# Vector-engine share of the attention exponential rewritten on integer bit fields, with both engines' exponentials scaled by eight

A Trainium2 kernel in raw Bass, reviewed for correctness before it was run.

## The reference

~~~python
import numpy as np
import jax
import jax.numpy as jnp
def _softmax(x, axis=-1):
    return jax.nn.softmax(x, axis=axis)
def _gelu(x):
    return jax.nn.gelu(x, approximate=True)
def _silu(x):
    return jax.nn.silu(x)
def _sigmoid(x):
    return jax.nn.sigmoid(x)
def _layernorm(x, axis=-1, eps=1e-05):
    m = jnp.mean(x, axis=axis, keepdims=True)
    v = jnp.var(x, axis=axis, keepdims=True)
    return (x - m) / jnp.sqrt(v + eps)
def _scatter_add(tgt, idx, src, axis=0):
    return tgt.at[idx].add(src)
def _segment_sum(src, seg, n):
    return jax.ops.segment_sum(src, seg, n)
kernel_name = 'mk_adaln_d1_jaxref_r4_7e2388'
def setup_inputs(seed: int=0):
    np.random.seed(seed)
    _w = jnp.asarray
    def _L0_attn_setup():
        import jax, jax.numpy as jnp
        import numpy as np
        EMBED_DIM = 256
        NUM_HEADS = 16
        DEPTH = 12
        HEAD_DIM = EMBED_DIM // NUM_HEADS // 2
        LAMBDA_INIT = float(0.8 - 0.6 * np.exp(-0.3 * DEPTH))
        B, T = (2, 512)
        key = jax.random.key(seed)
        ks = jax.random.split(key, 10)
        s = 0.02
        return {'query': jax.random.normal(ks[0], (B, T, EMBED_DIM), jnp.float32), 'Wq': jax.random.normal(ks[1], (EMBED_DIM, EMBED_DIM), jnp.float32) * s, 'Wk': jax.random.normal(ks[2], (EMBED_DIM, EMBED_DIM), jnp.float32) * s, 'Wv': jax.random.normal(ks[3], (EMBED_DIM, EMBED_DIM), jnp.float32) * s, 'Wo': jax.random.normal(ks[4], (EMBED_DIM, EMBED_DIM), jnp.float32) * s, 'lambda_q1': jax.random.normal(ks[5], (HEAD_DIM,), jnp.float32) * 0.1, 'lambda_k1': jax.random.normal(ks[6], (HEAD_DIM,), jnp.float32) * 0.1, 'lambda_q2': jax.random.normal(ks[7], (HEAD_DIM,), jnp.float32) * 0.1, 'lambda_k2': jax.random.normal(ks[8], (HEAD_DIM,), jnp.float32) * 0.1, 'subln_w': jnp.ones((2 * HEAD_DIM,), jnp.float32)}
    _L0_attn_in = _L0_attn_setup()
    def _L0_ffn_setup():
        import jax, jax.numpy as jnp
        import numpy as np
        EPS = 1e-05
        @jax.custom_vjp
        def ste_quantize(w):
            scale = jnp.maximum(jnp.mean(jnp.abs(w)), EPS)
            return jnp.clip(jnp.round(w / scale), -1.0, 1.0)
        def _ste_fwd(w):
            return (ste_quantize(w), None)
        def _ste_bwd(_, g):
            return (g,)
        ste_quantize.defvjp(_ste_fwd, _ste_bwd)
        key = jax.random.key(seed)
        k1, k2 = jax.random.split(key)
        x = jax.random.normal(k1, (8, 2048, 256), dtype=jnp.float32)
        weight = jax.random.normal(k2, (256, 256), dtype=jnp.float32) * 0.02
        return {'x': x, 'weight': weight}
    _L0_ffn_in = _L0_ffn_setup()
    _L0_c = _w((lambda *s: np.random.randn(*s).astype(np.float32) * 0.05)(4, 256))
    _L0_wmod = _w((lambda *s: np.random.randn(*s).astype(np.float32) * 0.05)(256, 6 * 256) * 256 ** (-0.5))
    _d = {'L0_attn_query': _L0_attn_in['query'], 'L0_attn_Wq': _L0_attn_in['Wq'], 'L0_attn_Wk': _L0_attn_in['Wk'], 'L0_attn_Wv': _L0_attn_in['Wv'], 'L0_attn_Wo': _L0_attn_in['Wo'], 'L0_attn_lambda_q1': _L0_attn_in['lambda_q1'], 'L0_attn_lambda_k1': _L0_attn_in['lambda_k1'], 'L0_attn_lambda_q2': _L0_attn_in['lambda_q2'], 'L0_attn_lambda_k2': _L0_attn_in['lambda_k2'], 'L0_attn_subln_w': _L0_attn_in['subln_w'], 'L0_ffn_weight': _L0_ffn_in['weight'], 'L0_c': _L0_c, 'L0_wmod': _L0_wmod}
    _x0 = _d['L0_attn_query']
    _d['L0_attn_query'] = jax.random.normal(jax.random.fold_in(jax.random.key(seed), 1), (4, 2048, 256), dtype=_x0.dtype)
    del _x0
    return _d
def reference(L0_attn_query, L0_attn_Wq, L0_attn_Wk, L0_attn_Wv, L0_attn_Wo, L0_attn_lambda_q1, L0_attn_lambda_k1, L0_attn_lambda_q2, L0_attn_lambda_k2, L0_attn_subln_w, L0_ffn_weight, L0_c, L0_wmod):
    def _L0_attn_ref(query, Wq, Wk, Wv, Wo, lambda_q1, lambda_k1, lambda_q2, lambda_k2, subln_w):
        import jax, jax.numpy as jnp
        import numpy as np
        EMBED_DIM = 256
        NUM_HEADS = 16
        DEPTH = 12
        HEAD_DIM = EMBED_DIM // NUM_HEADS // 2
        LAMBDA_INIT = float(0.8 - 0.6 * np.exp(-0.3 * DEPTH))
        B, T = (2, 512)
        Bsz, Tt, E = query.shape
        H, hd = (NUM_HEADS, HEAD_DIM)
        scaling = hd ** (-0.5)
        q = jnp.einsum('bte,fe->btf', query, Wq).reshape(Bsz, Tt, 2 * H, hd).transpose(0, 2, 1, 3)
        k = jnp.einsum('bse,fe->bsf', query, Wk).reshape(Bsz, Tt, 2 * H, hd).transpose(0, 2, 1, 3)
        v = jnp.einsum('bse,fe->bsf', query, Wv).reshape(Bsz, Tt, H, 2 * hd).transpose(0, 2, 1, 3)
        q = q * scaling
        scores = jnp.einsum('bhtd,bhsd->bhts', q, k)
        attn_w = jax.nn.softmax(scores.astype(jnp.float32), axis=-1).astype(q.dtype)
        lam1 = jnp.exp(jnp.sum(lambda_q1 * lambda_k1))
        lam2 = jnp.exp(jnp.sum(lambda_q2 * lambda_k2))
        lam = lam1 - lam2 + LAMBDA_INIT
        aw = attn_w.reshape(Bsz, H, 2, Tt, Tt)
        aw = aw[:, :, 0] - lam * aw[:, :, 1]
        attn = jnp.einsum('bhts,bhsd->bhtd', aw, v)
        x32 = attn.astype(jnp.float32)
        normed = (x32 * jax.lax.rsqrt(jnp.mean(x32 * x32, axis=-1, keepdims=True) + 1e-05)).astype(attn.dtype)
        attn = normed * subln_w
        attn = attn * (1.0 - LAMBDA_INIT)
        out = attn.transpose(0, 2, 1, 3).reshape(Bsz, Tt, H * 2 * hd)
        return jnp.einsum('bte,fe->btf', out, Wo)
    def _L0_ffn_ref(x, weight):
        import jax, jax.numpy as jnp
        import numpy as np
        EPS = 1e-05
        @jax.custom_vjp
        def ste_quantize(w):
            scale = jnp.maximum(jnp.mean(jnp.abs(w)), EPS)
            return jnp.clip(jnp.round(w / scale), -1.0, 1.0)
        def _ste_fwd(w):
            return (ste_quantize(w), None)
        def _ste_bwd(_, g):
            return (g,)
        ste_quantize.defvjp(_ste_fwd, _ste_bwd)
        w_ternary = ste_quantize(weight)
        scale = jnp.maximum(jnp.mean(jnp.abs(weight)), EPS)
        return jnp.einsum('bsi,oi->bso', x, w_ternary * scale)
    x = L0_attn_query
    mod = (_silu(L0_c) @ L0_wmod).reshape(L0_c.shape[0], 6, 1, -1)
    sa, ca, ga, sb, cb, gb = (mod[:, 0], mod[:, 1], mod[:, 2], mod[:, 3], mod[:, 4], mod[:, 5])
    ga = (2 * (ga >= 0) - 1) * jnp.maximum(jnp.abs(ga), 0.25)
    gb = (2 * (gb >= 0) - 1) * jnp.maximum(jnp.abs(gb), 0.25)
    h = _layernorm(x, axis=-1) * (1 + ca) + sa
    x = x + ga * _L0_attn_ref(h, L0_attn_Wq, L0_attn_Wk, L0_attn_Wv, L0_attn_Wo, L0_attn_lambda_q1, L0_attn_lambda_k1, L0_attn_lambda_q2, L0_attn_lambda_k2, L0_attn_subln_w)
    h = _layernorm(x, axis=-1) * (1 + cb) + sb
    x = x + gb * _L0_ffn_ref(h, L0_ffn_weight)
    return x
_drawn_inputs = setup_inputs
def setup_inputs(seed=0):
    import zlib
    import numpy as np
    out = dict(_drawn_inputs(seed))
    spreads = {'L0_attn_subln_w': (1.0, 0.6)}
    factors = {'L0_attn_Wq': 4.673,
     'L0_attn_Wk': 4.588,
     'L0_attn_Wv': 4.17,
     'L0_attn_Wo': 4.221,
     'L0_attn_lambda_q1': 8.0,
     'L0_attn_lambda_k1': 8.0,
     'L0_attn_lambda_q2': 8.0,
     'L0_attn_lambda_k2': 8.0}
    for name, (base, spread) in spreads.items():
        noise = np.random.default_rng([zlib.crc32(name.encode()), seed]).standard_normal(out[name].shape)
        drawn = base * np.exp(spread * noise) if base else spread * noise
        out[name] = jnp.asarray(drawn.astype(out[name].dtype))
    for name, factor in factors.items():
        out[name] = (out[name] * factor).astype(out[name].dtype)
    return out
~~~

## The kernel before

This version passed the check below.

Parts that the change does not touch are left out, as marked.

~~~python
from contextlib import ExitStack
import numpy as np
import concourse.bass as bass
from concourse import mybir
ALU = mybir.AluOpType
ACT = mybir.ActivationFunctionType
AX = mybir.AxisListType
F32 = mybir.dt.float32
BF16 = mybir.dt.bfloat16
F16 = mybir.dt.float16
P = 128
POLY = [-2.135305643081665, 4.020981311798096, 4.626499652862549, -0.9490653276443481]
SHIFT = 1.2185084819793701
LEAD = 1.3595123291015625
BIAS = (126.0 + LEAD) / 4.0 - 64.0
ROUND = 1.5 * 2.0 ** 21
QUARTER_LOG2E = float(np.log2(np.e) / 4.0)
EXP_LOW = -87.0
UNIT = 8.0
SQUARE = UNIT * UNIT
SQUARE_PAIR = float(np.array([SQUARE, SQUARE], np.float16).view(np.float32)[0])
def wait_alone(eng, sem, value, passed):
    eng.wait_ge(sem, value)
    eng.sem_inc(passed, 1)
class Chain:
    def __init__(self, eng, sem, start, passed=None):
        self.eng, self.sem, self.start, self.count, self.passed = eng, sem, start, 0, passed
# ... lines 28 to 33 left out
def adaln_diff_attention(nc, x, wqT, wkT, wvT, woT, lq1, lk1, lq2, lk2, subln, wfT, cT, wmod, out):
    B, T, E = x.shape
    HD = lq1.shape[0]
    VD = 2 * HD
    NH = E // VD
    NS = 2 * NH
    NG = NS // 4
    CH = 512
    NC = T // CH
    NB = T // P
    BPC = CH // P
    EC = E // P
    HEADS = 4
    WIDE = 3
    RING = 2
    PRING = 7
    OPEN = 4
    BEHIND = 2
    SPARE = 3
    APART = 3
    LONG = 6
    NORMED = 8
    THREE, TWO, OVER, EARLY = 1335, 910, 500, 6
    ROOM_THREE, ROOM_TWO, LEAD_THREE, LEAD_TWO, GROUP, PIECE = 1008, 583, 606, 181, 998, 430
    VW = 32
    PARTS = 2
    UNITS = NC * NB
    BODY = 2 * UNITS
    SEGS = 2 * NC
    GP = NG // 2
    assert GP == NC
    ROWS = 3
    ROW_RUNS = [(0, 2), (2, 1)]
    KQ = HD * ROWS
    KS_ROWS = KQ + 1
    assert KS_ROWS <= 32
    FIRST_TILES = (2, 3, 0, 1)
    BOX = NC + 1
    HEADROOM = 20.0
    MAX_SLACK = 80.0
    MAX_SIZE = 256.0
    LAMBDA_INIT = float(0.8 - 0.6 * np.exp(-0.3 * 12))
    SCALING = float(np.float32(HD ** -0.5))
    EPS = 1e-5
    A_STEPS, E_STEPS = 8, 6
    PIECES = 4
    HALF = NB // 2
    M_BLOCKS = 3
    M_BOUNDS = -(-NB // M_BLOCKS)
    FIRST_BANKS = (0, 1, 4, 5, 2, 3, 4)
    M_STEPS = M_BOUNDS + NC + 1
    FIRST_MADE = [0, 1, 2, 3, M_BOUNDS + 1, 4, 5] + [M_BOUNDS] + [M_BOUNDS + 1 + k for k in range(1, NC)]
    CRIT = M_BOUNDS
    LAST = B * GP - 1
    ALL_SEGS = B * GP * SEGS
    def close(first):
        return [first + p for p in range(PIECES)]
    def part(p):
        return [p // 2 * NB + u for u in ((5, 6, 7, 8) if p % 2 else (0, 1, 2, 3))]
    A_TURN = [part(p) for p in range(7)] + [close(3 * NB + 7)]
    E_TURN = [close(3 * NB + 13), close(4 * NB + 3), part(10), close(5 * NB + 7), part(12), close(6 * NB + 14)]
    A_FIRST = [(2, 3, 4, 6, 8, 10, 12, 13), (0, 1, 2, 4, 6, 8, 10, 12)]
    M_TURN = [4 * NB + 13, 4 * NB + 14, 4 * NB + 15, 5 * NB + 12, 5 * NB + 13, 5 * NB + 14] + [6 * NB + 8 + k for k in range(NC + 1)]
    LATE = LAST - 1
    E_LATE = [[2 * NG // 2 + 2 + 8 * tc + d for d in (0, 1, 3, 4, 5, 6)] for tc in range(NC - 1)]
    E_LAST = {4 * SEGS - 2: close(BODY - NB), 4 * SEGS - 1: close(BODY - NB + 5)}
# ... lines 100 to 103 left out
    def steps_of(body):
# ... lines 105 to 119 left out
        else:
            for tc, places in enumerate(E_LATE):
                for i, p in enumerate(places):
# ... lines 123 to 125 left out
                    elif LATE + p // (2 * SEGS) == body:
                        put("e", b * NC + tc, [()] * i + [part(p % (2 * SEGS))])
        if turn:
            for i, u in enumerate(M_TURN):
                assert u not in at, (body, "m", i, u)
                at[u] = ("m", b + 1, i, PIECES - 1)
        return at
    S_LINKS, S_BOTH, E_LINKS = 4, 2, 2
    SEG_PAIRS = ALL_SEGS // 2
    D_UNITS = ((4, 6), (8, 10))
    D_AT = (14, 15)
    D_LINKS = 6
    def shared(k):
        b, gp, seg = k // (GP * SEGS), k // SEGS % GP, k % SEGS
        turn = gp == GP - 1 and b < B - 1
        if k in (0, ALL_SEGS - 1):
            return 0
        if turn and seg >= 3:
            return {3: 1, 5: 1, 7: 1}.get(seg, 0)
        light = {("a", 0): 1, ("a", 1): 1, ("a", 6): 2, ("a", 7): 2, ("e", 0): 2, ("e", 2): 1, ("e", 3): 1, ("e", 4): 2, ("e", 5): 2}
        steps = {step[0:3:2] for u, step in steps_of(k // SEGS).items() if u // NB == seg}
        normed = norm_at(k // SEGS) // NB == seg and k // SEGS + 1 < (B - 1) * GP
        return 2 if sum(light.get(step, 3) for step in steps) <= 5 and not normed else 1
    SHARED = [shared(k) for k in range(ALL_SEGS)]
    SHARES = [sum(SHARED[:k]) for k in range(ALL_SEGS + 1)]
    SEG_BANKS = NB * HEADS
    BATCH_BANKS = GP * SEGS * SEG_BANKS
    BATCH_SLOTS = -(-BATCH_BANKS // WIDE)
    BATCH_UNITS = GP * BODY
    ALL_SLOTS = B * BATCH_SLOTS
# ... lines 156 to 175 left out
    D_BANKS = [bank_id(k, u, j) for k in range(ALL_SEGS) for places in d_places(k) for u, j in places]
    D_ORDER = {n: i for i, n in enumerate(D_BANKS)}
# ... lines 178 to 187 left out
    KEY_ORDER = [[key_order(k, j) for j in range(HEADS)] for k in range(ALL_SEGS)]
    def group_banks(g):
        return [bank_id(g // NB, KEY_ORDER[g // NB][j][g % NB], j) for j in range(HEADS)]
    NEEDS = [max(slot_of(n) for n in group_banks(g) if n not in D_ORDER) if any(n not in D_ORDER for n in group_banks(g)) else 0
             for g in range(ALL_SEGS * NB)]
    LAST_USE = {}
# ... lines 194 to 225 left out
                    closed = s
            lead = min(lead, LEAD_TWO if mixed else LEAD_THREE)
            groups_at.append(made)
            steps_at.append(done)
        return groups_at, steps_at, closed_at, g
    GROUPS_AT, STEPS_AT, CLOSED_AT, GROUPS_LEFT = schedule()
    GROUP_SLOT = {g: s for s, made in enumerate(GROUPS_AT) for g in made}
    def groups_behind(b):
        return [g for made in GROUPS_AT[b * BATCH_SLOTS:(b + 1) * BATCH_SLOTS] for g in made if g < b * (GP * SEGS * NB)]
    SHARE_COST = (695, 1230, 695, 1225, 1225, 1225, 1225)
    STARTS = [0]
    for s in range(ALL_SLOTS):
        STARTS.append(STARTS[-1] + (TWO if any(n in D_ORDER for n in slot_banks(s)) else THREE))
    def evacuation(s, kind, i):
        return 815 if kind == "a" and i < 2 or kind == "e" and i in (2, 3) else 850 if kind == "m" else 700
    def first_slot(kind, job, i, start):
        return next((s for s in range(start, ALL_SLOTS) if any(step == (kind, job, i, 0) for step in STEPS_AT[s])), ALL_SLOTS)
    def order_of(b):
        order, later, clock, before = [], [], 0, b * BATCH_UNITS - 1
        def put(entry, cost):
            nonlocal clock
            order.append(entry)
            clock += cost
            if entry[0] == "sums" and (entry[1] % 2 or entry[1] == ALL_SEGS - 2):
                later.append((slot_of((entry[1] + 1) * SEG_BANKS) + 12, clock + 3300, 900, ("norms", entry[1])))
            elif entry[0] == "read" and D_ORDER[entry[1]] % 2:
                share = D_ORDER[entry[1]] // 2
                due = GROUP_SLOT.get(next(g for g in range(entry[1] // SEG_BANKS * NB, ALL_SEGS * NB) if entry[1] in group_banks(g)), ALL_SLOTS)
                later.extend((due, 0, SHARE_COST[part], ("share", share, part)) for part in range(7))
            elif entry[0] == "evacuate" and entry[1] == "a" and 2 <= entry[3] < 6:
                later.append((ALL_SLOTS, 0, 1400 if entry[3] < 4 else 2040, ("bounds", entry[2], entry[3] - 2)))
            elif entry[0] == "evacuate" and entry[1] == "e" and entry[3] == 1:
                due = first_slot("e", entry[2], 2, entry[4])
                later.append((due - EARLY, 0, 2300, ("e_stats", entry[2])))
            elif entry[0] == "e_stats":
                due = first_slot("e", entry[1], 2, 0)
                later.append((due - 2, clock + 1300, 1400, ("e_apply", entry[1])))
            elif entry[0] == "a_stats":
                later.append((first_slot("a", entry[1], 0, 0), clock + 1300, 1400, ("a_apply", entry[1])))
        def fill(until, slot):
            while later:
                later.sort(key=lambda task: task[0])
                shares = [task for task in later if task[3][0] == "share"]
                heads = [task for task in later if task not in shares or task is shares[0]]
                ready = [task for task in heads if task[0] <= slot] or [task for task in heads if task[1] <= clock and clock + task[2] <= until + OVER]
# ... lines 271 to 322 left out
    LAST_JOB = (B - 1) * NC
    FINAL = B * NC - 1
    LAST_BANKS = (2, 3, 0, 1)
    LAST_TURN = 4
    Q = CH // 2
# ... lines 328 to 332 left out
    M_LINKS = 2 + 4 + M_BOUNDS + 1
    ROW_LOADS = 2 * HEADS
    GROUP_LOADS = ROW_LOADS + 1 + 1
    CHUNK_LOADS = ROW_LOADS + 1
# ... lines 337 to 342 left out
    EXACT_LOADS = (NG + 1) * ROW_LOADS + NC + 1
    A_STORES = 4 * len(ROW_RUNS) + 1
    DMA = 16
    q_scr = nc.dram_tensor("q_scr", [B, E, ROWS, T], F16, kind="Internal").ap()
    k_scr = nc.dram_tensor("k_scr", [B, E, ROWS, T], F16, kind="Internal").ap()
    v_scr = nc.dram_tensor("v_scr", [B, NG, P, NB, 2 * VW], F32, kind="Internal").ap()
    m_scr = nc.dram_tensor("m_scr", [B, NS, T], F16, kind="Internal").ap()
    attn_scr = nc.dram_tensor("attn_scr", [B, E, T], F32, kind="Internal").ap()
    mod_scr = nc.dram_tensor("mod_scr", [B, 2, E], F32, kind="Internal").ap()
    with ExitStack() as ctx:
        def sb(name, shape, dt=F32):
            return ctx.enter_context(nc.sbuf_tensor(name, shape, dt))
        def sem(name):
            return ctx.enter_context(nc.semaphore(name))
        ident = sb("ident", [P, P])
        ident_h = sb("ident_h", [P, P], F16)
        ones = sb("ones", [P, P])
        neg_half = sb("neg_half", [P, 16])
        wq, wk, wv, wo, wf = (sb(f"w_{n}", [P, EC, E]) for n in ("q", "k", "v", "o", "f"))
        wmod_sb = sb("wmod_sb", [P, EC, 6 * E])
        c_sb = sb("c_sb", [P, EC, B])
        c_exp = sb("c_exp", [P, EC, B])
        silu = sb("silu", [P, EC, B])
        cols_sb = sb("cols_sb", [P, 4, EC, B])
        gates = sb("gates", [P, 4, E])
        mod_sb, gate_abs, gate_sign = gates[0:B, 0:2, :], gates[0:B, 2, :], gates[0:B, 3, :]
        w_sum = sb("w_sum", [P, 1])
        w_scale = sb("w_scale", [P, 1])
# ... lines 371 to 445 left out
        ps = ctx.enter_context(nc.psum_tensor("ps", [P, 8, 512], F32))
# ... lines 447 to 456 left out
        def half_bank(h):
            return (pv, aux)[h][:, h * Q:(h + 1) * Q]
        def score_bank(n):
            return slot_of(n) % RING * WIDE + place_in(n)
        def probs_of(n):
            if n in D_ORDER:
                block, half = divmod(D_ORDER[n] - 2 * SHARES[n // SEG_BANKS], 2)
                return d_probs[:, block, half, :]
            return probs[:, slot_of(n) % PRING, place_in(n), :]
        def exps_of(s):
            places = [place_in(n) for n in slot_banks(s) if n not in D_ORDER]
            return slice(places[0], places[-1] + 1, 2 if places == [0, 2] else 1)
        sp_passed, pool_passed, pe_passed, dve_passed = (sem(f"{e}_passed") for e in ("sp", "pool", "pe", "dve"))
        consts_set = sem("consts_set")
        c_loaded = sem("c_loaded")
        wmod_rest_loaded = sem("wmod_rest_loaded")
        small_loaded = sem("small_loaded")
        qkv_loaded = sem("qkv_loaded")
        out_loaded = sem("out_loaded")
        cols_product = sem("cols_product")
        cols_done = sem("cols_done")
        late_product = sem("late_product")
        p_turned = sem("p_turned")
        p_turned_read = sem("p_turned_read")
# ... lines 481 to 565 left out
        def _(sp):
# ... lines 567 to 789 left out
            last_store(2, 1, 4)
            last_store(3, 1, 5)
            sp.wait_ge(e_stored, B * NC * DMA)
            sp.wait_ge(last_stored, 3 * DMA)
        @block.gpsimd
        def _(pool):
            def clear(tile, word):
                nc.gpsimd.memset(tile[:, :].bitcast(F32), word).then_inc(consts_set, 1)
            nc.gpsimd.memset(neg_half[:, :], -0.5).then_inc(consts_set, 1)
            clear(keys[0], SQUARE_PAIR)
            nc.gpsimd.memset(ident[:, :], 0.0).then_inc(ident_set, 1)
            pool.wait_ge(ident_set, 1)
            nc.gpsimd.affine_select(out=ident[:, :], in_=ident[:, :], compare_op=ALU.not_equal, fill=1.0, base=0,
                                    pattern=[[-1, P]], channel_multiplier=1).then_inc(ident_set, 1)
            pool.wait_ge(ident_set, 2)
            nc.gpsimd.tensor_copy(ident_h[:, :], ident[:, :]).then_inc(ident_set, 1)
            nc.gpsimd.memset(head_mask[:, :], 1.0).then_inc(ident_set, 1)
            pool.wait_ge(ident_set, 4)
            nc.gpsimd.affine_select(out=head_mask[:, :], in_=head_mask[:, :], compare_op=ALU.is_ge, fill=0.0, base=0,
                                    pattern=[[-HD, NS // EC]], channel_multiplier=1).then_inc(ident_set, 1)
            pool.wait_ge(ident_set, 5)
            nc.gpsimd.affine_select(out=head_mask[:, :], in_=head_mask[:, :], compare_op=ALU.is_ge, fill=0.0, base=HD - 1,
                                    pattern=[[HD, NS // EC]], channel_multiplier=-1).then_inc(ident_set, 1)
            pool.wait_ge(consts_set, 2)
            def a_power(job):
                pool.wait_ge(a_var, job + 1)
                nc.gpsimd.tensor_tensor(a_rstd[:, :], a_ve[:, :], neg_half[:, 0:BPC], ALU.pow).then_inc(a_rstd_done, 1)
            def a_split_parts(job, i):
                src = a_qk[:, i, :]
# ... lines 819 to 822 left out
                link.then(nc.gpsimd.tensor_copy(a_parts[:, i, 0, :], src))
                nc.gpsimd.tensor_tensor(a_parts[:, i, 1, :], src, a_parts[:, i, 0, :], ALU.subtract).then_inc(a_split, 1)
                pool.wait_ge(a_split, (job + 1) * 4 + i + 1)
            def e_power(job):
                pool.wait_ge(e_var, job + 1)
                nc.gpsimd.tensor_tensor(e_rstd[:, :], e_ve[:, :], neg_half[:, 0:BPC], ALU.pow).then_inc(e_rstd_done, 1)
            a_power(0)
            pool.wait_ge(a_normed, 1)
            nc.gpsimd.memset(a_v[:, :, :, :, :], 0.0).then_inc(consts_set, 1)
            pool.wait_ge(consts_set, 3)
            nc.gpsimd.memset(a_v[:, :, :, :, VD:VD + 1], 1.0).then_inc(consts_set, 1)
            nc.gpsimd.memset(ones[:, :], 1.0).then_inc(consts_set, 1)
            a_power(1)
            clear(keys[1], SQUARE_PAIR)
            def low(tc, p):
                i = FIRST_TILES[p]
                pool.wait_ge(p_head, tc * 4 + p + 1)
                nc.gpsimd.tensor_tensor(first_parts(tc, i)[:, 1, :], a_qk[:, i, :], first_parts(tc, i)[:, 0, :], ALU.subtract).then_inc(a_split, 1)
            for tc in range(NC):
                if 0 < tc < NC - 1:
# ... lines 843 to 848 left out
            for b in range(B):
                if b == B - 1:
                    pool.wait_ge(m_evacuated, B * M_STEPS)
                    for tile in keys[2:]:
                        nc.gpsimd.memset(tile.bitcast(F32), SQUARE_PAIR).then_inc(late_cleared, 1)
                held, shares = [], SHARES[b * GP * SEGS]
                for what, *task in order_of(b):
                    if what == "a_stats":
                        a_power(task[0])
                    elif what == "e_stats":
                        e_power(task[0])
                    elif what == "sums" and (task[0] % 2 and task[0] < ALL_SEGS - 1 or task[0] == ALL_SEGS - 2):
                        rows = slice(0, P if task[0] % 2 else 64)
                        pool.wait_ge(seg_ms_done, task[0] // 2 + 1)
                        nc.gpsimd.tensor_tensor(seg_rs[rows, :], seg_ms[rows, :], neg_half[rows, :], ALU.pow).then_inc(seg_rs_done, 1)
                    elif what == "evacuate" and task[0] == "a" and 2 <= task[2] < 6:
                        held.append(task)
                    elif what == "share" and task[1] == 6:
                        shares = task[0] + 1
                    if shares == SHARES[min(ALL_SEGS, unit_of(held[0][3]) // NB + 1)] if held else False:
                        if shares:
                            pool.wait_ge(d_done, shares)
                        for kind, job, i, slot in held:
                            a_split_parts(job, i - 2)
                        held = []
                for kind, job, i, slot in held:
                    a_split_parts(job, i - 2)
            for h in range(2):
                pool.wait_ge(seg_ms_done, SEG_PAIRS + 1 + h)
                c = slice(h * (Q // 32), (h + 1) * (Q // 32))
                nc.gpsimd.tensor_tensor(seg_rs[0:64, c], seg_ms[0:64, c], neg_half[0:64, c], ALU.pow).then_inc(seg_rs_done, 1)
            for h in range(2):
                pool.wait_ge(e_var, FINAL + 1 + h)
                nc.gpsimd.tensor_tensor(e_rstd[:, 2 * h:2 * h + 2], e_ve[:, 2 * h:2 * h + 2], neg_half[:, 0:2], ALU.pow).then_inc(e_rstd_done, 1)
        @block.scalar
        def _(act):
            for w, src in ((wq, wqT), (wk, wkT), (wv, wvT)):
                act.dma_start(w[:, :, :], src.rearrange("(c p) f -> p c f", p=P)).then_inc(qkv_loaded, DMA)
            act.wait_ge(c_loaded, DMA)
            nc.scalar.activation(c_exp[:, :, :], c_sb[:, :, :], ACT.Exp, scale=-1.0).then_inc(c_exp_done, 1)
            def turned(tc):
                if tc == 0:
                    act.wait_ge(cols_done, 1)
                for i in range(EC):
                    act.wait_ge(p_turned, tc * EC + i + 1)
                    nc.scalar.activation(p_hT[tc % 2][:, i, :], ps[:, i, :], ACT.Identity, bias=cols_sb[:, 0, i, 0:1], scale=cols_sb[:, 1, i, 0:1]).then_inc(p_turned_read, 1)
            def projected(tc, p):
                i = FIRST_TILES[p]
                act.wait_ge(p_projected, tc * 4 + p + 1)
                if tc > 0:
                    act.wait_ge(a_split, 4 + (tc - 1) * 4 + p + 1)
                    act.wait_ge(p_bounded, (tc - 1) * 4 + p + 1)
                if i < 2:
                    nc.scalar.activation(a_qk[:, i, :], ps[:, 2 + i, :], ACT.Copy, scale=SCALING * UNIT).then_inc(p_projected_read, 1)
                else:
                    nc.scalar.activation(a_qk[:, i, :], ps[:, 2 + i, :], ACT.Copy, scale=UNIT, accum_out=a_sum[:, i - 2, tc:tc + 1]).then_inc(p_projected_read, 1)
                if tc > 1 and p == 0:
                    act.wait_ge(p_stored[tc % 2], 4 * len(ROW_RUNS) * DMA)
                act.wait_ge(p_projected_read, tc * 4 + p + 1)
                nc.scalar.activation(first_parts(tc, i)[:, 0, :], a_qk[:, i, :], ACT.Copy).then_inc(p_head, 1)
            def valued(tc):
                if tc == 0:
                    act.wait_ge(consts_set, 5)
                else:
                    act.wait_ge(p_v_stored, tc * DMA)
                for j in range(2):
                    act.wait_ge(p_valued, tc * 2 + j + 1)
                    for n in range(2):
                        last = nc.scalar.activation(a_v[:, :, 2 * j + n, :, 0:VD], ps[:, 6 + j, n * E:(n + 1) * E].rearrange("p (g h d) -> p g h d", g=NG, h=2), ACT.Copy)
                    last.then_inc(p_valued_read, 1)
            turned(0)
            for tc in range(NC):
# ... lines 921 to 923 left out
                    turned(tc + 1)
                valued(tc)
            act.wait_ge(lam_sum_done, 1)
            nc.scalar.activation(lam_exp[:, :], lam_sum[:, :], ACT.Exp).then_inc(lam_exp_done, 1)
            nc.scalar.activation(act_open[:, :], lam_sum[:, :], ACT.Exp).then_inc(exp_done, RING)
            for k in range(NC):
                act.wait_ge(m_product, FIRST_MADE.index(CRIT + 1 + k) + 1)
                nc.scalar.activation(m_parts[:, k * CH:(k + 1) * CH], ps[0:NS, k, :], ACT.Copy).then_inc(p_maxima, 1)
            act.wait_ge(p_stored[1], (4 + 2) * (len(ROW_RUNS) * DMA))
            for s in range(ALL_SLOTS):
                act.wait_ge(scores_ready, s + 1)
                if s >= PRING:
                    act.wait_ge(pv_done, OPEN + LAST_USE[s - PRING] + 1)
                at, base = exps_of(s), s % RING * WIDE
                nc.scalar.activation(probs[:, s % PRING, at, :], ps[:, base + at.start:base + at.stop:at.step, :], ACT.Exp, scale=1.0 / SQUARE).then_inc(exp_done, 1)
            for h in range(2):
                for c in range(EC):
                    act.wait_ge(last_turned, h * EC + c + 1)
                    nc.scalar.activation(e_hT[:, c, h * Q:(h + 1) * Q], ps[:, LAST_TURN + c, h * Q:(h + 1) * Q], ACT.Identity,
                                         bias=cols_sb[:, 2, c, B - 1:B], scale=cols_sb[:, 3, c, B - 1:B]).then_inc(last_turned_read, 1)
        @block.tensor
        def _(pe):
            def columns(kinds, bank):
                for n, kind in enumerate(kinds):
# ... lines 948 to 960 left out
            def token_product(hT, w, n, c, bank):
# ... lines 962 to 964 left out
                return last
            def feature_product(w, f, hT, half, c, bank):
                t = slice(half * (CH // 2), (half + 1) * (CH // 2))
                for j in range(0, P, 32):
# ... lines 969 to 1016 left out
            def scores(s):
                for n in slot_banks(s):
                    if n % HEADS == 0:
                        rows_ready(n // SEG_BANKS, n % SEG_BANKS // HEADS)
                pe.wait_ge(exp_done, s + 1)
                if s >= RING and reads_below(s - RING):
                    pe.wait_ge(d_read, reads_below(s - RING))
                for n in slot_banks(s):
                    k, u, j = n // SEG_BANKS, n % SEG_BANKS // HEADS, n % HEADS
# ... lines 1026 to 1036 left out
            def weighted(g):
                k, i, banks = g // NB, g % NB, group_banks(g)
                buf = place_of(k // SEGS, k % SEGS)[0]
                if i == 0:
                    pe.wait_ge(pv_read, k + 1)
                pe.wait_ge(exp_done, RING + NEEDS[g] + 1)
                shares = [SHARES[k] + (D_ORDER[n] - 2 * SHARES[k]) // 2 + 1 for n in banks if n in D_ORDER]
                if shares:
                    pe.wait_ge(d_done, max(shares))
                if k == ALL_SEGS - 1:
                    h = i // (NB // 2)
# ... lines 1048 to 1231 left out
        def _(dve):
            V = nc.vector
            def norm_stats(link, src, ve, var_sem):
# ... lines 1235 to 1239 left out
                link.then(last)
                V.tensor_scalar(ve[:, :], moments[:, :, 1], EPS, None, ALU.add).then_inc(var_sem, 1)
            def norm_apply(src, rstd, rstd_sem, job, done):
                dve.wait_ge(rstd_sem, job + 1)
# ... lines 1244 to 1270 left out
            def columns(first, bank):
                two = bank[:, 0:2 * EC * B].rearrange("p (k i b) -> p k i b", k=2, i=EC)
                V.tensor_copy(cols_sb[:, first, :, :], two[:, 0, :, :])
                V.tensor_scalar(cols_sb[:, first + 1, :, :], two[:, 1, :, :], 1.0, None, ALU.add).then_inc(cols_done, 1)
            dve.wait_ge(cols_product, 1)
            columns(0, ps[:, 7, :])
# ... lines 1277 to 1309 left out
            def e_evacuate(job, i, bank=aux):
# ... lines 1311 to 1317 left out
                if i in (2, 3):
                    V.tensor_scalar(e_hT[:, i - 2, :], bank, cols_sb[:, 3, i - 2, b:b + 1], cols_sb[:, 2, i - 2, b:b + 1], ALU.mult, ALU.add).then_inc(e_evacuated, 1)
                    return
                base, dst = (e_x, e_x2) if i < 2 else (e_x2, e_y)
                V.tensor_tensor(dst[:, n0:n0 + 2, :], two, base[:, n0:n0 + 2, :], ALU.add).then_inc(e_evacuated, 1)
                dve.wait_ge(e_evacuated, job * E_STEPS + i + 1)
            def gate_weights(b):
# ... lines 1325 to 1331 left out
            def e_stats(job):
                norm_stats(Chain(dve, e_chain, job * E_LINKS), e_x2, e_ve, e_var)
            def e_apply(job):
                norm_apply(e_x2, e_rstd, e_rstd_done, job, e_normed)
            d_blocks = [d_probs[:, r, :, :].rearrange("p h c -> p (h c)") for r in range(2)]
            def block_y(j):
                return d_blocks[1] if j else d_y[:, :]
            def share_read(n):
                j, half = divmod(D_ORDER[n] - 2 * SHARES[n // SEG_BANKS], 2)
                dve.wait_ge(scores_ready, slot_of(n) + 1)
                V.tensor_scalar(block_y(j)[:, half * CH:(half + 1) * CH], ps[:, score_bank(n), :], EXP_LOW * SQUARE, QUARTER_LOG2E / SQUARE, ALU.max, ALU.mult).then_inc(d_read, 1)
            def share_part(share, part):
                k = D_BANKS[2 * share] // SEG_BANKS
                j = share - SHARES[k]
                link, y, out = Chain(dve, d_chain, share * D_LINKS + part), block_y(j), d_blocks[j]
                if part == 0:
                    dve.wait_ge(d_read, 2 * (share + 1))
                    link.then(V.tensor_scalar(d_n, y, ROUND, -ROUND, ALU.add, ALU.add))
                elif part == 1:
                    link.then(V.scalar_tensor_tensor(d_y[:, :], d_n, SHIFT, y, ALU.subtract, ALU.subtract))
                elif part == 2:
                    link.then(V.tensor_scalar(d_n.bitcast(mybir.dt.int32), d_n, BIAS, 2.0 ** 25, ALU.add, ALU.mult))
                elif part == 3:
                    link.then(V.scalar_tensor_tensor(out, d_y[:, :], -POLY[0], d_y[:, :], ALU.add, ALU.mult))
                elif part == 4:
                    link.then(V.scalar_tensor_tensor(out, out, POLY[1], out, ALU.add, ALU.mult))
                elif part == 5:
                    link.then(V.scalar_tensor_tensor(out, out, POLY[2], d_y[:, :], ALU.add, ALU.mult))
                else:
                    V.scalar_tensor_tensor(out, out, -POLY[3], d_n, ALU.add, ALU.mult).then_inc(d_done, 1)
                    dve.wait_ge(d_done, share + 1)
            NQ = CH // 32
            def last_sums(h):
                c, columns = slice(h * (Q // 32), (h + 1) * (Q // 32)), slice(h * Q, (h + 1) * Q)
                link = Chain(dve, s_chain, SEG_PAIRS * (2 * S_LINKS + S_BOTH) - S_LINKS + h * (S_LINKS + S_BOTH))
                dve.wait_ge(pv_done, OPEN + (ALL_SEGS - 1) * NB + (h + 1) * (NB // 2))
                V.transpose(seg_t[:, c, :].rearrange("p c d -> p (c d)"), half_bank(h)).then_inc(pv_read, 1)
                dve.wait_ge(pv_read, ALL_SEGS + 1 + h)
                link.then(V.reciprocal(seg_r[:, c], seg_t[:, c, VD]))
                link.then(V.scalar_tensor_tensor(seg_w[:, c, :], seg_t[:, c, 0:VD], coef[:, 0:1],
                                                 seg_r[:, c].rearrange("p (c o) -> p c o", o=1).broadcast_to([P, Q // 32, VD]), ALU.mult, ALU.mult))
                link.then(V.tensor_copy(seg_w2[0:64, c, :], seg_w[64:128, c, :]))
                link.then(V.tensor_tensor(seg_d[0:64, c, :], seg_w[0:64, c, :], seg_w2[0:64, c, :], ALU.add))
                link.then(V.tensor_tensor(seg_sq[0:64, c, :], seg_d[0:64, c, :], seg_d[0:64, c, :], ALU.mult))
                link.then(V.tensor_reduce(seg_ss[0:64, c], seg_sq[0:64, c, :], axis=AX.X, op=ALU.add))
                V.tensor_scalar(seg_ms[0:64, c], seg_ss[0:64, c], 1.0 / VD, EPS, ALU.mult, ALU.add).then_inc(seg_ms_done, 1)
            def last_norms(h):
                c = slice(h * (Q // 32), (h + 1) * (Q // 32))
# ... lines 1380 to 1389 left out
            def last_evacuate(h, product, src, dst, each):
                for n in ((2 * h, 2 * h + 1) if each else (2 * h,)):
                    many = 1 if each else 2
                    dve.wait_ge(last_product, product + n % 2)
                    V.tensor_tensor(dst[:, n:n + many, :], ps[:, LAST_BANKS[n]:LAST_BANKS[n] + many, 0:E], src[:, n:n + many, :], ALU.add).then_inc(last_evacuated, 1)
            def last_stats(h):
                link, blocks = Chain(dve, e_chain, (FINAL + h) * E_LINKS), (2 * h, 2 * h + 1)
# ... lines 1397 to 1401 left out
                link.then(last)
                V.tensor_scalar(e_ve[:, 2 * h:2 * h + 2], moments[:, 2 * h:2 * h + 2, 1], EPS, None, ALU.add).then_inc(e_var, 1)
            def last_apply(h):
                dve.wait_ge(e_rstd_done, FINAL + 1 + h)
# ... lines 1406 to 1408 left out
            def segment_sums(body, s):
# ... lines 1410 to 1421 left out
                if second or k == ALL_SEGS - 2:
                    rows = slice(0, P if second else 64)
                    link.then(V.tensor_tensor(seg_sq[rows, :, :], seg_d[rows, :, :], seg_d[rows, :, :], ALU.mult))
                    link.then(V.tensor_reduce(seg_ss[rows, :], seg_sq[rows, :, :], axis=AX.X, op=ALU.add))
                    V.tensor_scalar(seg_ms[rows, :], seg_ss[rows, :], 1.0 / VD, EPS, ALU.mult, ALU.add).then_inc(seg_ms_done, 1)
            def segment_norms(body, s):
                k = body * SEGS + s
# ... lines 1429 to 1435 left out
            HH = NS // EC
# ... lines 1437 to 1455 left out
            def m_evacuate(link, m, i, bank=aux):
                dve.wait_ge(m_product, m * M_STEPS + (i if m else FIRST_MADE.index(i)) + 1)
                if i < M_BOUNDS:
# ... lines 1459 to 1461 left out
                    link.then(V.tensor_reduce(cols, bound[:, :, 0:NC], axis=AX.X, op=ALU.max))
                    V.tensor_tensor(m_slack[:, first * NS:over * NS], cols, bound[:, :, NC], ALU.subtract).then_inc(m_evacuated, 1)
                    if i == M_BOUNDS - 1:
                        dve.wait_ge(m_evacuated, m * M_STEPS + M_BOUNDS)
                        link.then(V.tensor_reduce(m_crit[:, 2:3], m_slack[:, :], axis=AX.X, op=ALU.max))
                        V.tensor_tensor(m_crit[:, 0:1], m_crit[:, 1:2], m_crit[:, 2:3], ALU.max).then_inc(m_crit_done, 1)
                        maxima_split(m_split_done, slice(0 if m else BPC, NB))
                elif i == CRIT:
                    V.tensor_reduce(m_worst[:, :], bank[0:1, 0:P], axis=AX.X, op=ALU.max).then_inc(m_evacuated, 1)
                    dve.wait_ge(m_evacuated, m * M_STEPS + CRIT + 1)
                    V.tensor_scalar(m_flag[:, :], m_worst[:, :], MAX_SLACK * SQUARE, None, ALU.is_gt).then_inc(m_flag_set, 1)
                else:
                    k = i - CRIT - 1
                    V.tensor_copy(m_parts[:, k * CH:(k + 1) * CH], bank[0:NS, :]).then_inc(m_evacuated, 1)
            def maxima_split(done, blks=slice(0, NB)):
                V.tensor_scalar(m_split[:, blks, :], m_cols[:, blks, :], -1.0 / SQUARE, HEADROOM, ALU.mult, ALU.add).then_inc(done, 1)
            for tc in range(NC):
                if tc < NC - 1:
# ... lines 1480 to 1496 left out
                if tc == 1:
                    dve.wait_ge(out_loaded, 2 * DMA)
                    V.tensor_reduce(w_sum[:, :], wf[:, :, :], axis=AX.XY, op=ALU.add, apply_absolute_value=True).then_inc(w_sum_done, 1)
                    dve.wait_ge(small_loaded, 4 * DMA)
                    lam4 = lam_in[:, :, :].rearrange("p (i j) d -> p i j d", j=2)
                    link.then(V.tensor_tensor(lam_prod[:, :, :], lam4[:, :, 0, :], lam4[:, :, 1, :], ALU.mult))
                    V.tensor_reduce(lam_sum[:, :], lam_prod[:, :, :], axis=AX.X, op=ALU.add).then_inc(lam_sum_done, 1)
            dve.wait_ge(p_bounded, NC * 4)
            m_sizes(mlink)
# ... lines 1506 to 1534 left out
            for b in range(B):
                dve.wait_ge(m_flag_set, b + 1)
                exact = dve.value_load(m_flag[0:1, 0:1], min_val=0, max_val=1)
                with dve.If(exact > 0):
                    runs = dve.snap(exact_runs, min_val=0, max_val=B - 1)
                    with dve.Fori(0, NG) as g:
                        for n in range(4 * NB):
                            head, blk = n // NB, n % NB
                            wait_alone(dve, m_scores, (runs * NG + g) * (4 * NB) + n + 1, dve_passed)
                            V.tensor_reduce(m_cols[:, blk, bass.ds(g * 4 + head, 1)], ps[:, 4 * (n % 2):4 * (n % 2) + 4, :], axis=AX.XY, op=ALU.max).then_inc(m_reduced, 1)
                    wait_alone(dve, m_reduced, (runs + 1) * NG * (4 * NB) + 2, dve_passed)
                    maxima_split(exact_split)
# ... lines 1547 to 1605 left out
_OUTS = [((4, 2048, 256), "float32")]
def kernel(**inputs):
# ... lines 1608 to 1620 left out
    for name, a in laid:
        a = np.ascontiguousarray(a)
        arrays[f"in_{name}_dram"] = a
        args.append(nc.dram_tensor(f"in_{name}_dram", a.shape, mybir.dt.from_np(a.dtype), kind="ExternalInput").ap())
    for i, (shape, dtype) in enumerate(_OUTS):
        args.append(nc.dram_tensor(f"out_{i}_dram", shape, mybir.dt.from_np(np.dtype(dtype)), kind="ExternalOutput").ap())
# ... lines 1627 to 1630 left out
~~~

## The change

The Vector engine takes some score banks off ScalarE and computes their exponentials itself. The new version writes the scaled score as an int32 fixed-point logarithm. It cuts the whole and fractional parts out with bitwise operations and evaluates a factored polynomial, so a share takes six instructions instead of seven and two of them run in the faster single-source mode. The polynomial yields eight times the exponential, so ScalarE adds ln 8 through a bias column and the factor cancels when the softmax row is divided by its sum.

~~~diff
--- before.py
+++ after.py
@@ -7,15 +7,16 @@
 AX = mybir.AxisListType
 F32 = mybir.dt.float32
 BF16 = mybir.dt.bfloat16
 F16 = mybir.dt.float16
+I32 = mybir.dt.int32
 P = 128
-POLY = [-2.135305643081665, 4.020981311798096, 4.626499652862549, -0.9490653276443481]
-SHIFT = 1.2185084819793701
-LEAD = 1.3595123291015625
-BIAS = (126.0 + LEAD) / 4.0 - 64.0
-ROUND = 1.5 * 2.0 ** 21
-QUARTER_LOG2E = float(np.log2(np.e) / 4.0)
+POLY = [-0.9341297723814943, 2.4233820625103575, 5.176821583615651, 1.7852414559499343]
+POLY_SCALE = 0.2812099198503226
+EIGHT = float(np.log(8.0))
+WHOLE_BITS, PART_BITS, PART_SIGN = 0x7F800000, 0x007FFFFF, -0x41800000
+WHOLE_FLIP = 0x40000000 | int(np.float32(POLY_SCALE).view(np.int32)) & PART_BITS
+LOG2E_BITS = float(np.log2(np.e) * 2.0 ** 23)
 EXP_LOW = -87.0
 UNIT = 8.0
 SQUARE = UNIT * UNIT
 SQUARE_PAIR = float(np.array([SQUARE, SQUARE], np.float16).view(np.float32)[0])
@@ -133,9 +134,9 @@
     S_LINKS, S_BOTH, E_LINKS = 4, 2, 2
     SEG_PAIRS = ALL_SEGS // 2
     D_UNITS = ((4, 6), (8, 10))
     D_AT = (14, 15)
-    D_LINKS = 6
+    D_LINKS = 5
     def shared(k):
         b, gp, seg = k // (GP * SEGS), k // SEGS % GP, k % SEGS
         turn = gp == GP - 1 and b < B - 1
         if k in (0, ALL_SEGS - 1):
@@ -231,9 +232,9 @@
     GROUPS_AT, STEPS_AT, CLOSED_AT, GROUPS_LEFT = schedule()
     GROUP_SLOT = {g: s for s, made in enumerate(GROUPS_AT) for g in made}
     def groups_behind(b):
         return [g for made in GROUPS_AT[b * BATCH_SLOTS:(b + 1) * BATCH_SLOTS] for g in made if g < b * (GP * SEGS * NB)]
-    SHARE_COST = (695, 1230, 695, 1225, 1225, 1225, 1225)
+    SHARE_COST = (695, 695, 1225, 1225, 1225, 1225)
     STARTS = [0]
     for s in range(ALL_SLOTS):
         STARTS.append(STARTS[-1] + (TWO if any(n in D_ORDER for n in slot_banks(s)) else THREE))
     def evacuation(s, kind, i):
@@ -250,9 +251,9 @@
                 later.append((slot_of((entry[1] + 1) * SEG_BANKS) + 12, clock + 3300, 900, ("norms", entry[1])))
             elif entry[0] == "read" and D_ORDER[entry[1]] % 2:
                 share = D_ORDER[entry[1]] // 2
                 due = GROUP_SLOT.get(next(g for g in range(entry[1] // SEG_BANKS * NB, ALL_SEGS * NB) if entry[1] in group_banks(g)), ALL_SLOTS)
-                later.extend((due, 0, SHARE_COST[part], ("share", share, part)) for part in range(7))
+                later.extend((due, 0, SHARE_COST[part], ("share", share, part)) for part in range(6))
             elif entry[0] == "evacuate" and entry[1] == "a" and 2 <= entry[3] < 6:
                 later.append((ALL_SLOTS, 0, 1400 if entry[3] < 4 else 2040, ("bounds", entry[2], entry[3] - 2)))
             elif entry[0] == "evacuate" and entry[1] == "e" and entry[3] == 1:
                 due = first_slot("e", entry[2], 2, entry[4])
@@ -357,8 +358,9 @@
         ident = sb("ident", [P, P])
         ident_h = sb("ident_h", [P, P], F16)
         ones = sb("ones", [P, P])
         neg_half = sb("neg_half", [P, 16])
+        eight = sb("eight", [P, 1])
         wq, wk, wv, wo, wf = (sb(f"w_{n}", [P, EC, E]) for n in ("q", "k", "v", "o", "f"))
         wmod_sb = sb("wmod_sb", [P, EC, 6 * E])
         c_sb = sb("c_sb", [P, EC, B])
         c_exp = sb("c_exp", [P, EC, B])
@@ -467,8 +469,9 @@
             places = [place_in(n) for n in slot_banks(s) if n not in D_ORDER]
             return slice(places[0], places[-1] + 1, 2 if places == [0, 2] else 1)
         sp_passed, pool_passed, pe_passed, dve_passed = (sem(f"{e}_passed") for e in ("sp", "pool", "pe", "dve"))
         consts_set = sem("consts_set")
+        eight_set = sem("eight_set")
         c_loaded = sem("c_loaded")
         wmod_rest_loaded = sem("wmod_rest_loaded")
         small_loaded = sem("small_loaded")
         qkv_loaded = sem("qkv_loaded")
@@ -795,8 +798,9 @@
         def _(pool):
             def clear(tile, word):
                 nc.gpsimd.memset(tile[:, :].bitcast(F32), word).then_inc(consts_set, 1)
             nc.gpsimd.memset(neg_half[:, :], -0.5).then_inc(consts_set, 1)
+            nc.gpsimd.memset(eight[:, :], EIGHT).then_inc(eight_set, 1)
             clear(keys[0], SQUARE_PAIR)
             nc.gpsimd.memset(ident[:, :], 0.0).then_inc(ident_set, 1)
             pool.wait_ge(ident_set, 1)
             nc.gpsimd.affine_select(out=ident[:, :], in_=ident[:, :], compare_op=ALU.not_equal, fill=1.0, base=0,
@@ -862,9 +866,9 @@
                         pool.wait_ge(seg_ms_done, task[0] // 2 + 1)
                         nc.gpsimd.tensor_tensor(seg_rs[rows, :], seg_ms[rows, :], neg_half[rows, :], ALU.pow).then_inc(seg_rs_done, 1)
                     elif what == "evacuate" and task[0] == "a" and 2 <= task[2] < 6:
                         held.append(task)
-                    elif what == "share" and task[1] == 6:
+                    elif what == "share" and task[1] == 5:
                         shares = task[0] + 1
                     if shares == SHARES[min(ALL_SEGS, unit_of(held[0][3]) // NB + 1)] if held else False:
                         if shares:
                             pool.wait_ge(d_done, shares)
@@ -929,14 +933,15 @@
             for k in range(NC):
                 act.wait_ge(m_product, FIRST_MADE.index(CRIT + 1 + k) + 1)
                 nc.scalar.activation(m_parts[:, k * CH:(k + 1) * CH], ps[0:NS, k, :], ACT.Copy).then_inc(p_maxima, 1)
             act.wait_ge(p_stored[1], (4 + 2) * (len(ROW_RUNS) * DMA))
+            act.wait_ge(eight_set, 1)
             for s in range(ALL_SLOTS):
                 act.wait_ge(scores_ready, s + 1)
                 if s >= PRING:
                     act.wait_ge(pv_done, OPEN + LAST_USE[s - PRING] + 1)
                 at, base = exps_of(s), s % RING * WIDE
-                nc.scalar.activation(probs[:, s % PRING, at, :], ps[:, base + at.start:base + at.stop:at.step, :], ACT.Exp, scale=1.0 / SQUARE).then_inc(exp_done, 1)
+                nc.scalar.activation(probs[:, s % PRING, at, :], ps[:, base + at.start:base + at.stop:at.step, :], ACT.Exp, bias=eight[:, 0:1], scale=1.0 / SQUARE).then_inc(exp_done, 1)
             for h in range(2):
                 for c in range(EC):
                     act.wait_ge(last_turned, h * EC + c + 1)
                     nc.scalar.activation(e_hT[:, c, h * Q:(h + 1) * Q], ps[:, LAST_TURN + c, h * Q:(h + 1) * Q], ACT.Identity,
@@ -1338,28 +1343,26 @@
                 return d_blocks[1] if j else d_y[:, :]
             def share_read(n):
                 j, half = divmod(D_ORDER[n] - 2 * SHARES[n // SEG_BANKS], 2)
                 dve.wait_ge(scores_ready, slot_of(n) + 1)
-                V.tensor_scalar(block_y(j)[:, half * CH:(half + 1) * CH], ps[:, score_bank(n), :], EXP_LOW * SQUARE, QUARTER_LOG2E / SQUARE, ALU.max, ALU.mult).then_inc(d_read, 1)
+                V.tensor_scalar(block_y(j)[:, half * CH:(half + 1) * CH].bitcast(I32), ps[:, score_bank(n), :], EXP_LOW * SQUARE, LOG2E_BITS / SQUARE, ALU.max, ALU.mult).then_inc(d_read, 1)
             def share_part(share, part):
                 k = D_BANKS[2 * share] // SEG_BANKS
                 j = share - SHARES[k]
-                link, y, out = Chain(dve, d_chain, share * D_LINKS + part), block_y(j), d_blocks[j]
+                link, y, out = Chain(dve, d_chain, share * D_LINKS + part), block_y(j).bitcast(I32), d_blocks[j]
                 if part == 0:
                     dve.wait_ge(d_read, 2 * (share + 1))
-                    link.then(V.tensor_scalar(d_n, y, ROUND, -ROUND, ALU.add, ALU.add))
+                    link.then(V.tensor_scalar(d_n.bitcast(I32), y, WHOLE_BITS, WHOLE_FLIP, ALU.bitwise_and, ALU.bitwise_xor))
                 elif part == 1:
-                    link.then(V.scalar_tensor_tensor(d_y[:, :], d_n, SHIFT, y, ALU.subtract, ALU.subtract))
+                    link.then(V.tensor_scalar(d_y[:, :].bitcast(I32), y, PART_BITS, PART_SIGN, ALU.bitwise_and, ALU.bitwise_or))
                 elif part == 2:
-                    link.then(V.tensor_scalar(d_n.bitcast(mybir.dt.int32), d_n, BIAS, 2.0 ** 25, ALU.add, ALU.mult))
+                    link.then(V.scalar_tensor_tensor(d_y[:, :], d_y[:, :], POLY[0], d_y[:, :], ALU.add, ALU.mult))
                 elif part == 3:
-                    link.then(V.scalar_tensor_tensor(out, d_y[:, :], -POLY[0], d_y[:, :], ALU.add, ALU.mult))
+                    link.then(V.scalar_tensor_tensor(out, d_y[:, :], POLY[1], d_y[:, :], ALU.add, ALU.mult))
                 elif part == 4:
-                    link.then(V.scalar_tensor_tensor(out, out, POLY[1], out, ALU.add, ALU.mult))
-                elif part == 5:
                     link.then(V.scalar_tensor_tensor(out, out, POLY[2], d_y[:, :], ALU.add, ALU.mult))
                 else:
-                    V.scalar_tensor_tensor(out, out, -POLY[3], d_n, ALU.add, ALU.mult).then_inc(d_done, 1)
+                    V.scalar_tensor_tensor(out, out, POLY[3], d_n, ALU.add, ALU.mult).then_inc(d_done, 1)
                     dve.wait_ge(d_done, share + 1)
             NQ = CH // 32
             def last_sums(h):
                 c, columns = slice(h * (Q // 32), (h + 1) * (Q // 32)), slice(h * Q, (h + 1) * Q)
~~~

## The check

The check is the build for the chip, then a run in the instruction-level simulator with its race detector on. The run must end, and the outputs must be finite and agree with the reference within bounds. The ways it can end:

A. it passes
B. a data race: two accesses to the same memory (SBUF, PSUM or DRAM) that nothing orders, a PSUM bank conflict among them
C. a semaphore race: a wait that different increments can meet, or an increment or clear that is not ordered with a wait and can change what the wait sees
D. deadlock or hang: instructions wait on each other for ever, whether the build finds the cycle, the simulator stops, or the run times out
E. NaN or inf turns up in an output or on the way
F. wrong values: finite, but they differ from the reference by more than the check allows
G. a read of memory that was never written or still holds another tile's data, or an access out of bounds
H. the build refuses the kernel: no space, an operand or instruction that the hardware rules do not allow, or a check of the builder such as low-precision accumulation
I. the chip stops the program with an error

## The review, before the run

**Numerics of the new share.** `share_read` stores t·2^23 as int32, with t = x·log2(e). The clamp at -87 gives about -1.053e9 and x = 20 (`HEADROOM`) gives 2.4e8, so int32 does not overflow.

Part 0 keeps bits 23 to 30, which are floor(t) mod 256, and flips bit 30. The exponent field is then floor(t)+128. At the clamp, floor(t) = -126 gives field 2, a normal number. `WHOLE_FLIP` adds the mantissa of 0.28121, so `d_n` = 2^(n+1)·1.12484.

Part 1 ORs in `PART_SIGN` = 0xBE800000, so `d_y` = -(1+f)/4. Part 2 gives z = w² + 0.93413w with w = (1+f)/4. Parts 3 to 5 give (((z+2.42338)z+5.17682)z+1.78524)·`d_n`. Worked values, divided by 2^n:

- f=0: z=0.29603, 3.55606·2.24968 = 8.0000.
- f=0.25: 4.22890·2.24968 = 9.5137, wanted 9.5137.
- f=0.5: z=0.49092, 5.02903·2.24968 = 11.3137, wanted 11.3137.
- f=1: z=0.71707, 7.11212·2.24968 = 16.000.

The DVE result is therefore 8·exp(x). ScalarE now has `bias=eight[:, 0:1]` = ln 8, also 8·exp(x). The only other Exp calls are for lambda, silu and the `exp_done` opener. The factor cancels in `seg_r` times the numerator, before EPS is added. 8·e^20 is about 4e9, harmless in fp32.

**Scratch buffers.** `d_y` and `d_blocks[1]` now hold int32 patterns, some of which would read as NaN in fp32. They are read only through `y`, which is bitcast, in parts 0 and 1. Part 1 then overwrites `d_y`, and part 3 writes `out` from `d_y` alone, so no float operand sees raw integers. For j=0, part 1 is exactly in place; for j=1, `y` survives until part 3. `d_n` is written in part 0 and read in part 5; the next share's part 0 follows `dve.wait_ge(d_done, share + 1)`.

**Counts.** Parts 0 to 4 link and part 5 increments `d_done`: five links, matching `D_LINKS = 5` and the start `share * D_LINKS + part`. `range(6)`, the six `SHARE_COST` entries and Pool's `task[1] == 5` agree. PE still waits on one `d_done` per share.

**Bias column.** Pool writes `eight` before any wait and increments its own `eight_set`. ACT waits for 1 ahead of the slot loop. `consts_set` totals are unchanged.

**Order on DVE and Pool.** The lower costs can move tasks in `order_of`, but both engines walk the same list. Shares keep their due slots, and the stable sort keeps parts in sequence. Pool's wait on `d_done` covers only shares whose last part is already behind it in the list. The PE slot schedule is built from constants that did not change, so reuse of `d_probs` rests on the same `scores_ready` order as before.

**Operands and build.** Both bitwise instructions have int32 input and output and pair two bit operations. The Trainium skill's page on DVE scalar operands says bit-vector immediates travel as raw 32-bit patterns. All four constants fit signed int32. If they passed through fp32, only `WHOLE_FLIP` would round, by about 8e-6 relative. The fp32-to-int32 write conversion was already used by the old part 2. The bitcasts need `d_probs` and `d_y` to be 4 bytes wide. Their declarations are not shown, but the old code kept precise y values in both, and the 695 and 1225 ns costs fit fp32. One semaphore and one [P, 1] column are added; neither total is visible.

**Least trust.** The integer immediates of the two bitwise `tensor_scalar` calls, since no earlier line here used that path. Next come any assertions in the unseen part of `order_of`.

Chances: A 80%, B 3%, C 1%, D 3%, E 2%, F 4%, G 1%, H 5%, I 1%.

Forecast: A

## The result

The version passed the check. It also gave the right result on a Trainium2 chip.

## An earlier try

An earlier version of this change deadlocked:

~~~text
DeadlockException: Deadlock detected!
simulate(): machine quiescent with 52 timeline(s) still parked — deadlock:
  core 0 I-12916: parked on DeviceAcquire { device: Engine { engine: PE, component: WAIT_STAGE }, role: OTHER, parts: DeviceParts { mask: 65535, mode: 0 } }
  core 0 I-12916: parked on SemWait { wait: SyncWait { sync_type: semaphore, id: 207, ant_name: Some("d_read"), wait_mode: sem_ge_imm, wait_value: Some(23), wait_reg: None }, receive_overhead_ns: 29 }
  core 0 I-12917: parked on DeviceAcquire { device: Engine { engine: PE, component: WAIT_STAGE }, role: OTHER, parts: DeviceParts { mask: 65535, mode: 0 } }
  core 0 I-12918: parked on DeviceAcquire { device: Engine { engine: PE, component: WAIT_STAGE }, role: OTHER, parts: DeviceParts { mask: 65535, mode: 0 } }
  core 0 I-12920: parked on DeviceAcquire { device: Engine { engine: PE, component: WAIT_STAGE }, role: OTHER, parts: DeviceParts { mask: 65535, mode: 0 } }
  core 0 I-12921: parked on DeviceAcquire { device: Engine { engine: PE, component: WAIT_STAGE }, role: OTHER, parts: DeviceParts { mask: 65535, mode: 0 } }
[cut]
~~~

From that version to this one:

~~~diff
--- before.py
+++ after.py
@@ -861,19 +861,19 @@
                         a_power(task[0])
                     elif what == "e_stats":
                         e_power(task[0])
                     elif what == "sums" and (task[0] % 2 and task[0] < ALL_SEGS - 1 or task[0] == ALL_SEGS - 2):
                         rows = slice(0, P if task[0] % 2 else 64)
                         pool.wait_ge(seg_ms_done, task[0] // 2 + 1)
                         nc.gpsimd.tensor_tensor(seg_rs[rows, :], seg_ms[rows, :], neg_half[rows, :], ALU.pow).then_inc(seg_rs_done, 1)
                     elif what == "evacuate" and task[0] == "a" and 2 <= task[2] < 6:
                         held.append(task)
-                    elif what == "share" and task[1] == 6:
+                    elif what == "share" and task[1] == 5:
                         shares = task[0] + 1
                     if shares == SHARES[min(ALL_SEGS, unit_of(held[0][3]) // NB + 1)] if held else False:
                         if shares:
                             pool.wait_ge(d_done, shares)
                         for kind, job, i, slot in held:
                             a_split_parts(job, i - 2)
                         held = []
                 for kind, job, i, slot in held:
                     a_split_parts(job, i - 2)
~~~

## Which parts matter

Each of these was run through the same check:

- the change without its part at lines 799 to 866 (from `clear(keys[0], SQUARE_PAIR)`) of the kernel before: deadlocked ("DeadlockException: Deadlock detected! / simulate(): machine quiescent with 34 timeline(s) still parked — deadlock: /   core 0 I-11677: parked on DeviceAcquire { device: Engine { engine: PE, component: WAIT_STAGE }, role: OTHER, parts: DeviceParts { mask: 65535, mode: 0 } }")
- the change without its part at lines 933 to 938 (from `for s in range(ALL_SLOTS):`) of the kernel before: gave wrong values ("output 0 (4, 2048, 256): relative error 6.084e-02 (under 2e-2 is asked for); farthest at (0, 974, 9): 1.2722296714782715 for 0.8658249378204346")

## Why

**The factor of eight.** The Vector engine's share computes 8·exp(x) and ScalarE must match it, because both feed the same softmax sums.

On ScalarE the match is `ACT.Exp, bias=eight[:, 0:1], scale=1.0 / SQUARE`, with `EIGHT = float(np.log(8.0))`. Leaving out the ScalarE part of the change gave wrong values, with relative error 6.084e-02 where under 2e-2 is asked. With both sides scaled, the factor cancels in the division by the row sum, before EPS is added.

**The bit fields.** `share_read` writes t·2^23 as int32, with t = x·log2(e).
- Part 0 keeps floor(t) mod 256 and flips the top exponent bit, so the exponent field is floor(t)+128.
- At the unchanged clamp of -87, t is about -125.5, floor(t) is -126 and the field is 2.
- A slightly looser clamp would break this: at -89, floor(t) = -129 gives field 255, which with the mantissa from `WHOLE_FLIP` is NaN (not run).
- Part 1 ORs in 0xBE800000, giving -(1+f)/4, the argument for which the new `POLY` is written.

The integer patterns in `d_y` and `d_blocks[1]` are read only through the bitcast `y`. Part 1 overwrites `d_y`, and part 3 writes `out` from `d_y` alone. On DVE, `dve.wait_ge(d_done, share + 1)` closes a share before the next one reuses `d_n`.

**The number of the last part.** A share now has parts 0 to 5. Pool's walk of `order_of` counts finished shares with `elif what == "share" and task[1] == 5:`. It holds back the q/k splits until that count equals `SHARES[...]`.

The earlier try still had `== 6` there and deadlocked; the printed difference to this version is that line alone. With 6 the branch is never taken, so `shares` keeps its value from the start of the batch. A held split is then released early only if its segment's `SHARES` entry still equals that starting value. Otherwise it falls to the loop after the batch's whole list.

In Pool's code order the split therefore comes after later entries such as `pool.wait_ge(seg_ms_done, task[0] // 2 + 1)`, which need DVE to move on. The report shows PE parked on `d_read` at 23. In the code printed, only DVE's `share_read` increments that semaphore, so DVE had not completed its 23rd read. The natural closing link is DVE waiting for something that a held split must release. DVE's own wait is not in the part of the report printed and may lie in lines left out, so that link is inferred.

**The bias column.** Pool's `memset(eight[:, :], EIGHT).then_inc(eight_set, 1)` is the only increment of `eight_set`. It stands before any Pool wait, and ACT's `act.wait_ge(eight_set, 1)` stands before the slot loop, so Pool never needs ACT in order to reach it.

The run without Pool's part of the change deadlocked. That part holds both the memset and the 6-to-5 edit, so the run does not separate the two. By the code, the missing increment alone stops ACT for ever.

**Other counts.** Five links per share match `D_LINKS = 5` and the start `share * D_LINKS + part`. With 6 left there, the second share would start its count at 6 after only five increments and probably wait for ever (not run; the body of `Chain` is left out). `range(6)` matches the six `SHARE_COST` entries; `range(7)` would index past the end (not run).

**Not settled.** No run varies the bitwise constants, the clamp or `D_LINKS`. The exact cycle of the earlier deadlock is not fully printed.

## On a chip

A simulator pass leaves open whether the chip takes the integer immediates as raw bits and how it rounds the fp32-to-int32 write. The Trainium skill's page on DVE scalar operands supports the first, and the second costs at most about one unit of 2^-23 in t by the code's scaling. The right result reported on a Trainium2 chip covers both for the inputs run, and nothing shown goes beyond that.

## The review in hindsight

The forecast was right. The deciding steps were the worked values, which showed the DVE share to be 8·exp(x) and tied it to the ScalarE bias, and the line "`range(6)`, the six `SHARE_COST` entries and Pool's `task[1] == 5` agree". The earlier try deadlocked on exactly that last literal, and the run without the ScalarE part confirmed that ScalarE needs the factor.

One could have gone further. The review put least trust in the integer immediates and gave Pool's literal half a sentence, without asking what a stale value would do. The code showed the cost: with 6 the branch is never taken, held splits can sink behind later Pool waits on DVE, and the engines can stop each other. The final line was still checked and found correct.

## What to carry to other kernels

When the number of steps in a task changes, search every engine's program for literals that mean "the last step". An engine that only counts those steps can defer its work behind waits on the very engine that needs it, and the result can be a deadlock. When one engine's result is rescaled so that a factor cancels later, check that every other producer feeding the same sum carries the same factor. For a new constant with its own semaphore, check that the increment rides on the instruction that writes the constant and does not sit behind a wait that depends on its reader.
